# Re-timed software pipeline of the attention phase: new issue slots for score, key, value and probability products, a four-deep probability buffer, and shared storage for the clearing rows

A Trainium2 kernel in raw Bass, reviewed for correctness before it was run.

## The reference

~~~python
import numpy as np
import jax
import jax.numpy as jnp
def _softmax(x, axis=-1):
    return jax.nn.softmax(x, axis=axis)
def _gelu(x):
    return jax.nn.gelu(x, approximate=True)
def _silu(x):
    return jax.nn.silu(x)
def _sigmoid(x):
    return jax.nn.sigmoid(x)
def _layernorm(x, axis=-1, eps=1e-05):
    m = jnp.mean(x, axis=axis, keepdims=True)
    v = jnp.var(x, axis=axis, keepdims=True)
    return (x - m) / jnp.sqrt(v + eps)
def _scatter_add(tgt, idx, src, axis=0):
    return tgt.at[idx].add(src)
def _segment_sum(src, seg, n):
    return jax.ops.segment_sum(src, seg, n)
kernel_name = 'mk_flamingo_gated_d1_seqx_r4_19befd'
def setup_inputs(seed: int=0):
    np.random.seed(seed)
    _w = jnp.asarray
    def _rec_inputs():
        import jax
        import jax.numpy as jnp
        _rk = jax.random.key(seed)
        x = -0.0003929 + 0.9999 * jax.random.normal(jax.random.fold_in(_rk, 1), (8, 112, 256), jnp.float32)
        _lenS = 112 - jax.random.randint(jax.random.fold_in(_rk, 7), (8,), 0, max(1, 112 // 4) + 1, jnp.int32)
        _lenS2 = 375 - jax.random.randint(jax.random.fold_in(_rk, 8), (8,), 0, max(1, 375 // 4) + 1, jnp.int32)
        _ctx_768P = jax.random.normal(jax.random.fold_in(_rk, 11), (8, 16, 192), jnp.float32)
        _ctx_768c = jax.random.dirichlet(jax.random.fold_in(_rk, 511), 0.3 * jnp.ones((16,), jnp.float32), (8, 375))
        _ctx_768t = jnp.einsum('bsk,bkd->bsd', _ctx_768c, _ctx_768P)
        _ctx_768t = _ctx_768t * jax.lax.rsqrt(jnp.mean(jnp.square(_ctx_768t)) + 1e-12) * 0.953939
        ctx_768 = 2.09791e-05 + 1.00001 * (_ctx_768t + 0.3 * jax.random.normal(jax.random.fold_in(_rk, 611), (8, 375, 192), jnp.float32))
        _g = jax.random.normal(jax.random.fold_in(_rk, 9001), (2, 1), jnp.float32)
        _g = jnp.sign(_g) * jnp.maximum(jnp.abs(_g), 1.0) + (_g == 0) * 1.0
        g_xattn = _g[0]
        g_ffn = _g[1]
        return (x, ctx_768, g_xattn, g_ffn)
    x, ctx_768, g_xattn, g_ffn = _rec_inputs()
    def _L0_xattn_setup():
        import jax, jax.numpy as jnp
        import numpy as np
        QUERY_DIM = 256
        KEY_DIM = 192
        NUM_HEADS = 16
        HEAD_DIM = QUERY_DIM // NUM_HEADS
        SCALE = HEAD_DIM ** (-0.5)
        key = jax.random.key(seed)
        ks = jax.random.split(key, 11)
        B, Nq, Nk = (4, 1024, 256)
        s_q = QUERY_DIM ** (-0.5)
        s_k = KEY_DIM ** (-0.5)
        return {'query': jax.random.normal(ks[0], (B, Nq, QUERY_DIM), jnp.float32), 'key': jax.random.normal(ks[1], (B, Nk, KEY_DIM), jnp.float32), 'value': jax.random.normal(ks[2], (B, Nk, KEY_DIM), jnp.float32), 'Wq': jax.random.normal(ks[3], (QUERY_DIM, QUERY_DIM), jnp.float32) * s_q, 'bq': jnp.zeros((QUERY_DIM,), jnp.float32), 'Wk': jax.random.normal(ks[4], (KEY_DIM, QUERY_DIM), jnp.float32) * s_k, 'bk': jnp.zeros((QUERY_DIM,), jnp.float32), 'Wv': jax.random.normal(ks[5], (KEY_DIM, QUERY_DIM), jnp.float32) * s_k, 'bv': jnp.zeros((QUERY_DIM,), jnp.float32), 'Wo': jax.random.normal(ks[6], (QUERY_DIM, QUERY_DIM), jnp.float32) * s_q, 'bo': jnp.zeros((QUERY_DIM,), jnp.float32)}
    _L0_xattn_all = _L0_xattn_setup()
    _L0_xattn_in = {k: v for k, v in _L0_xattn_all.items() if k in ('Wq', 'bq', 'Wk', 'bk', 'Wv', 'bv', 'Wo', 'bo')}
    del _L0_xattn_all
    def _L0_ffn_setup():
        import jax, jax.numpy as jnp
        import numpy as np
        H = 256
        E = 8
        B, S = (4, 512)
        key = jax.random.key(seed)
        k1, k2, k3, k4 = jax.random.split(key, 4)
        x = jax.random.normal(k1, (B, S, H), dtype=jnp.float32)
        wg = jax.random.normal(k2, (H, E), dtype=jnp.float32) * 0.02
        W = jax.random.normal(k3, (E, H, H), dtype=jnp.float32) * 0.02
        b = jax.random.normal(k4, (E, H), dtype=jnp.float32) * 0.02
        return {'x': x, 'wg': wg, 'W': W, 'b': b}
    _L0_ffn_all = _L0_ffn_setup()
    _L0_ffn_in = {k: v for k, v in _L0_ffn_all.items() if k in ('wg', 'W', 'b')}
    del _L0_ffn_all
    return {'x': x, 'ctx_768': ctx_768, 'g_xattn': g_xattn, 'g_ffn': g_ffn, 'L0_xattn_Wq': _L0_xattn_in['Wq'], 'L0_xattn_bq': _L0_xattn_in['bq'], 'L0_xattn_Wk': _L0_xattn_in['Wk'], 'L0_xattn_bk': _L0_xattn_in['bk'], 'L0_xattn_Wv': _L0_xattn_in['Wv'], 'L0_xattn_bv': _L0_xattn_in['bv'], 'L0_xattn_Wo': _L0_xattn_in['Wo'], 'L0_xattn_bo': _L0_xattn_in['bo'], 'L0_ffn_wg': _L0_ffn_in['wg'], 'L0_ffn_W': _L0_ffn_in['W'], 'L0_ffn_b': _L0_ffn_in['b']}
def reference(x, ctx_768, g_xattn, g_ffn, L0_xattn_Wq, L0_xattn_bq, L0_xattn_Wk, L0_xattn_bk, L0_xattn_Wv, L0_xattn_bv, L0_xattn_Wo, L0_xattn_bo, L0_ffn_wg, L0_ffn_W, L0_ffn_b):
    import jax
    import jax.numpy as jnp
    def _L0_xattn_ref(query, key, value, Wq, bq, Wk, bk, Wv, bv, Wo, bo):
        import jax, jax.numpy as jnp
        import numpy as np
        QUERY_DIM = 256
        KEY_DIM = 192
        NUM_HEADS = 16
        HEAD_DIM = QUERY_DIM // NUM_HEADS
        SCALE = HEAD_DIM ** (-0.5)
        B, Nq, _ = query.shape
        Nk = key.shape[1]
        q = (query @ Wq + bq).reshape(B, Nq, NUM_HEADS, HEAD_DIM).transpose(0, 2, 1, 3)
        k = (key @ Wk + bk).reshape(B, Nk, NUM_HEADS, HEAD_DIM).transpose(0, 2, 1, 3)
        v = (value @ Wv + bv).reshape(B, Nk, NUM_HEADS, HEAD_DIM).transpose(0, 2, 1, 3)
        attn = jnp.einsum('bhqd,bhkd->bhqk', q, k) * SCALE
        attn = jax.nn.softmax(attn, axis=-1)
        out = jnp.einsum('bhqk,bhkd->bhqd', attn, v)
        out = out.transpose(0, 2, 1, 3).reshape(B, Nq, QUERY_DIM)
        return out @ Wo + bo
    def _L0_ffn_ref(x, wg, W, b):
        import jax, jax.numpy as jnp
        import numpy as np
        H = 256
        E = 8
        B, S = (4, 512)
        Bb, Ss, Hh = x.shape
        Ee = wg.shape[1]
        T = Bb * Ss
        C = T // Ee
        xt = x.reshape(T, Hh)
        logits = xt @ wg
        probs = jax.nn.softmax(logits, axis=-1)
        idx = jnp.argmax(probs, axis=-1)
        mask = jax.nn.one_hot(idx, Ee, dtype=xt.dtype)
        locations = jnp.cumsum(mask, axis=0) - mask
        mask = mask * (locations < C).astype(xt.dtype)
        gate = jnp.sum(probs * mask, axis=-1)
        loc_s = jnp.sum(locations * mask, axis=-1).astype(jnp.int32)
        loc_oh = jax.nn.one_hot(loc_s, C, dtype=xt.dtype)
        dispatch = mask[:, :, None] * loc_oh[:, None, :]
        combine = gate[:, None, None] * dispatch
        exp_in = jnp.einsum('tec,th->ech', dispatch, xt)
        exp_out = jnp.einsum('ech,efh->ecf', exp_in, W) + b[:, None, :]
        out = jnp.einsum('tec,ecf->tf', combine, exp_out)
        return out.reshape(Bb, Ss, Hh)
    x = x + jnp.tanh(g_xattn[0]) * _L0_xattn_ref(_layernorm(x, axis=-1), ctx_768, ctx_768, L0_xattn_Wq, L0_xattn_bq, L0_xattn_Wk, L0_xattn_bk, L0_xattn_Wv, L0_xattn_bv, L0_xattn_Wo, L0_xattn_bo)
    x = x + jnp.tanh(g_ffn[0]) * _L0_ffn_ref(_layernorm(x, axis=-1), L0_ffn_wg, L0_ffn_W, L0_ffn_b)
    return x
_drawn_inputs = setup_inputs
def setup_inputs(seed=0):
    import zlib
    import numpy as np
    out = dict(_drawn_inputs(seed))
    spreads = {'L0_xattn_bq': (0.0, 0.417),
     'L0_xattn_bk': (0.0, 0.8),
     'L0_xattn_bv': (0.0, 0.1),
     'L0_xattn_bo': (0.0, 0.1)}
    factors = {'L0_ffn_b': 8.0}
    for name, (base, spread) in spreads.items():
        noise = np.random.default_rng([zlib.crc32(name.encode()), seed]).standard_normal(out[name].shape)
        drawn = base * np.exp(spread * noise) if base else spread * noise
        out[name] = jnp.asarray(drawn.astype(out[name].dtype))
    for name, factor in factors.items():
        out[name] = (out[name] * factor).astype(out[name].dtype)
    return out
~~~

## The kernel before

This version passed the check below.

Parts that the change does not touch are left out, as marked.

~~~python
from contextlib import ExitStack
import numpy as np
import concourse.bass as bass
from concourse import mybir
F32 = mybir.dt.float32
BF16 = mybir.dt.bfloat16
I32 = mybir.dt.int32
ALU = mybir.AluOpType
ACT = mybir.ActivationFunctionType
AX = mybir.AxisListType
B, NQ, D = 8, 112, 256
NK, DC = 375, 192
H, HD = 16, 16
E, CAP = 8, 112
SLOTS = E * CAP
EPS = 1e-5
SCALE = HD ** -0.5
REST = DC - 128
CHUNKS = [(0, 128), (128, 128), (256, NK - 256)]
NCH = len(CHUNKS)
G = H // 4
UNITS = G * NCH
K_PART = (0, 0, 0, 1, 1, 2)
Q_PART = (0, 1, 2, 0, 1, 0)
STEP = 8
MAXROW = len(K_PART)
TWO_ONES = float(np.array([0x3F803F80], np.uint32).view(np.float32)[0])
FAR = 4096
KR = 3
VR = 2
TURN = 12
S_AT = 0
HEADS = ((0,), (1,), (2, 3), (4,), (5, 6), (7,), (8,), (9,), (10, 11), (12, 13), (14,), (15,))
K_AT, K_STEPS = -12, 3
KE_AT = (-10, -8)
KSPLIT_AT = (-9, -7)
LAY_AT = -7
V_AT, V_STEPS = 6, 5
VE_AT = (10, 11)
V_LATE = 6
SPLITMAX_AT, MAXT_AT, MROW_AT = 12, 13, 14
T_AT, PV_AT = 17, 18
XBO_AT = (22, 34, 46, 58, 70, 82, 94, 100)
CTX_AT = -22
CLEAR_AT, EXPERTS_AT = (42, 54), (55, 67, 79, 91)
NORM_AT, WO_AT, ADD_AT = (29, 30, 32), 33, 34
LN_AT, X2T_AT, LG_AT = 36, 39, 40
END = TURN * (B - 1) + PV_AT + UNITS
QG = ((0, 1), (1, 2), (2, 5), (5, 8))
GATHERED = 6
ROUTE0_AT, PLACE0_AT, ASSIGN0_AT = 104, 105, 106
LN6_AT, X2T6_AT, LG6_AT = 107, 110, 111
ROW = 2 * D + 2
X1, GATE, TOKEN = D, 2 * D, 2 * D + 1
def at(s, offset, length=TURN):
    b, n = divmod(s - offset, TURN)
    return (b, n) if 0 <= b < B and n < length else None
def head_of(b, n):
    return (2 * n if n < H // 2 else 2 * n - H + 1) if b == 0 else n
def units_at(s, offset):
    if not (found := at(s, offset)):
        return []
    b, n = found
    if b == B - 1:
        return [(b, n)]
    return [(b, n), (b, n + 1)] if n % 2 == 0 else []
def k_at(s, offset, third, length=1):
    if 0 <= s - third < length:
        return 2, s - third
    found = at(s, offset, length)
    return found if found and found[0] > 2 else None
def v_at(s, offset, length):
    found = at(s, offset, length)
    if found and found[0] in (0, B - 1):
        found = None
    late = at(s, offset + V_LATE, length)
    return late if late and late[0] == B - 1 else found
def v_block(c, h):
    return (8 + h, 32 + h, h if h < 8 else 16 + h)[c]
def build(nc, x, ctx, gx, gf, wq, wk, wv, bqkv, wo, bo, wg, wT, be, out):
    slots = nc.dram_tensor("slots", (SLOTS, ROW), F32).ap()
    out_rows = out.rearrange("b n d -> (b n) d")
    out_v = out.rearrange("b n d -> n b d")
    with ExitStack() as stack:
        def sb(name, shape, dt=F32):
            return stack.enter_context(nc.sbuf_tensor(name, shape, dt))
        def sem(name):
            return stack.enter_context(nc.semaphore(name))
        wq_sb = sb("wq_sb", [128, 2, D])
        wk_sb = sb("wk_sb", [128, 2, D])
        wv_sb = sb("wv_sb", [128, 2, D])
        wo_sb = sb("wo_sb", [128, 2, D])
        bqkv_sb = sb("bqkv_sb", [128, 6])
        bq_sb, bk_sb, bv_sb = bqkv_sb[:, 0:2], bqkv_sb[:, 2:4], bqkv_sb[:, 4:6]
        bo_sb = sb("bo_sb", [NQ, D])
        wg_sb = sb("wg_sb", [128, 2, E])
        be8 = sb("be8", [E, D])
        gate_sb = sb("gate_sb", [NQ, 2])
        tanh_sb = sb("tanh_sb", [NQ, 2])
        ident = sb("ident", [128, 128])
        ident_b = sb("ident_b", [NQ, NQ], BF16)
        before = sb("before", [NQ, NQ], BF16)
        every = sb("every", [NQ, NQ], BF16)
        expert_no = sb("expert_no", [NQ, B, E])
        empty = sb("empty", [CAP, ROW])
        x_sb = sb("x_sb", [NQ, B, D])
        rows = sb("rows", [NQ, B, ROW])
        ctx_sb = sb("ctx_sb", [128, B, 2, NK])
        xin = ctx_sb[0:CAP, :, :, :].rearrange("p b c n -> p (b c n)")[:, 0:E * ROW]\
            .rearrange("p (e r) -> p e r", e=E)
        early = sb("early", [128, 5888])
        xn = early[0:NQ, 0:B * D].rearrange("p (b d) -> p b d", b=B)
        xnT = early[:, 2048:2048 + 2 * B * NQ].rearrange("p (c n) -> p c n", c=2)
        rest_q = early[:, 3840:3840 + 2 * B * NQ]
        bv_wide = early[:, 5632:5632 + 2 * NQ].rearrange("p (g n) -> p g n", g=2)
        wT_sb = early[:, 0:E * 2 * D].rearrange("p (e c d) -> p e c d", e=E, c=2)
        xinT = early[:, 4096:4096 + E * 2 * CAP].rearrange("p (e c n) -> p e c n", e=E, c=2)
        parts_q = sb("parts_q", [128, 3, 2 * B * NQ], BF16)
        res = sb("res", [CAP, E, D])
        half = sb("half", [NQ, B])
        ve1 = sb("ve1", [NQ, B])
        ve2 = sb("ve2", [NQ, B])
        st1 = sb("st1", [NQ, B, 6])
        mv1 = sb("mv1", [NQ, B, 2])
        rs1 = sb("rs1", [NQ, B])
        parts_k = sb("parts_k", [128, 2, 3, 2, NK], BF16)
        kf = sb("kf", [128, 2, 2, NK])
        q6 = sb("q6", [128, H * B * NQ], BF16)
        k6_flat = sb("k6", [128, KR, H * NK + 16], BF16)
        v_sb = sb("v_sb", [128, VR, NCH * H, 32])
        nmax = sb("nmax", [NQ, 2, H])
        mrest = sb("mrest", [NQ, H])
        mparts = sb("mparts", [NQ, 3, H], BF16)
        mrows = sb("mrows", [3 * H, NQ], BF16)
        prob = sb("prob", [128, 3, 4 * NQ])
        table = sb("table", [128, 1])
        pvT = sb("pvT", [128, NQ * G])
        rden = sb("rden", [128, NQ * G // 32])
        onT = sb("onT", [128, NQ * 2])
        onorm = sb("onorm", [128, 2, NQ])
        st2 = sb("st2", [NQ, B, 6])
        mv2 = sb("mv2", [NQ, B, 2])
        rs2 = sb("rs2", [NQ, B])
        x2T = sb("x2T", [128, 2, 2, NQ])
        lg = sb("lg", [NQ, B, E])
        lmax = sb("lmax", [NQ, B])
        hit = sb("hit", [NQ, B, E])
        cand = sb("cand", [NQ, B, E])
        idx = sb("idx", [NQ, B])
        maskb = sb("maskb", [NQ, B, E], BF16)
        shifted = sb("shifted", [NQ, B, E])
        expd = sb("expd", [NQ, B, E])
        esum = sb("esum", [NQ, B])
        own = sb("own", [NQ, B, E])
        place = sb("place", [NQ, B])
        first = sb("first", [NQ, B])
# ... lines 157 to 162 left out
        last = q6[0:NQ, 0:4 * D].bitcast(F32).rearrange("p (t d) -> p t d", t=2)
        be_sb = k6_flat[0:CAP, 5 % KR, 0:2 * E * D].bitcast(F32).rearrange("p (e d) -> p e d", e=E)
        sc = [stack.enter_context(nc.psum_tensor(f"sc{i}", [128, 512], F32)) for i in range(2)]
        stp = [stack.enter_context(nc.psum_tensor(f"stp{i}", [128, 512], F32)) for i in range(2)]
        pj = [stack.enter_context(nc.psum_tensor(f"pj{i}", [128, 512], F32)) for i in range(2)]
        pv = stack.enter_context(nc.psum_tensor("pv", [128, 512], F32))
        misc = stack.enter_context(nc.psum_tensor("misc", [128, 512], F32))
# ... lines 170 to 287 left out
        def _(sp):
# ... lines 289 to 336 left out
            for s in range(END):
# ... lines 338 to 348 left out
                if s == 13:
                    load_ctx(3)
                    lay_q(2)
                if (found := at(s, CTX_AT, 1)) and found[0] > 3:
                    load_ctx(found[0])
                if s == 30:
                    lay_q(3)
                if s in CLEAR_AT:
                    sp.wait_ge(s_empty, 1)
                    for e in range(4 * CLEAR_AT.index(s), 4 * CLEAR_AT.index(s) + 4):
                        sp.dma_start(slots[e * CAP:(e + 1) * CAP, :], empty[:, :]).then_inc(s_cleared, 16)
                if s in EXPERTS_AT:
                    for e in range(2 * EXPERTS_AT.index(s), 2 * EXPERTS_AT.index(s) + 2):
                        load_expert(e)
                if s == 90:
                    sp.wait_ge(s_st, UNITS * 6)
                    sp.dma_start(be_sb, be.partition_broadcast(CAP)).then_inc(s_be, 16)
                    sp.dma_start(be8[:, :], be).then_inc(s_be8, 16)
                if s == 96:
                    sp.wait_ge(s_x1, GATHERED)
                    sp.dma_start(out_v[:, 0:GATHERED, :], rows[:, 0:GATHERED, X1:X1 + D]).then_inc(s_outx, 16)
            sp.wait_ge(s_scat, 16 * GATHERED)
            for e in range(E):
                sp.dma_start(xin[:, e, :], slots[e * CAP:(e + 1) * CAP, :]).then_inc(s_xin[e], 16)
            for t in range(2):
                sp.wait_ge(s_densed, 4 * (t + 1))
                sp.wait_ge(s_beTe, t + 1)
                sp.dma_start(out[GATHERED + t, :, :], last[:, t, :]).then_inc(s_outl, 16)
        @block.tensor
        def _(pe):
            def turn_xn(g):
                lo, hi = QG[g]
                if g < len(QG) - 1:
                    pe.wait_ge(s_xn, hi)
                else:
                    pe.wait_ge(s_xn3, hi - lo)
                for c, bank in ((0, misc), (1, pv)):
# ... lines 386 to 389 left out
            def project_q(g, m):
# ... lines 391 to 395 left out
                for c in range(2):
                    mm = pe.matmul(stp[m][:, 0:(hi - lo) * NQ], wq_sb[:, c, m * 128:(m + 1) * 128],
                                   xnT[:, c, lo * NQ:hi * NQ], start=(c == 0), stop=(c == 1))
                mm.then_inc(s_q, 1)
            def project_k(b, n):
                if b == 0 and n != 1:
                    pe.wait_ge(s_ctx0[n // 2], 16)
                    pe.wait_ge(s_wk[n // 2], 16)
                if b > 0 and n == 0:
                    pe.wait_ge(s_ctx[b], 16)
                if n < 2:
# ... lines 407 to 412 left out
                    pe.matmul(pj[n][:, 0:NK], wk_sb[:, 0, n * 128:(n + 1) * 128],
                              ctx_sb[:, b, 0, :], start=True, stop=False)
                else:
                    for m in range(2):
                        rows_in = slice(m * REST, (m + 1) * REST)
                        pe.matmul(pj[m][:, 0:NK], wk_sb[rows_in, 1, m * 128:(m + 1) * 128],
                                  ctx_sb[rows_in, b, 1, :], start=False, stop=True,
                                  tile_position=(m * REST, 0)).then_inc(s_k, 1)
            def project_v(b, n):
                def keys(c, rows_in, part):
                    k0, kn = CHUNKS[c]
                    return ctx_sb[rows_in, b, part, k0:k0 + kn]
                bank = sc if b == 0 else pj
                half = D // 2
                kn = CHUNKS[2][1]
                if n < 2 and b > 0:
                    newest = min(b + 1, B - 1)
                    pe.wait_ge(s_kf, 2 * (newest - 1) + n + 1)
# ... lines 431 to 438 left out
                if n == 3:
                    for c in range(2):
                        pe.matmul(bank[c][0:kn, 0:half], keys(2, slice(0, 128), 0),
                                  wv_sb[:, 0, c * half:(c + 1) * half], start=True, stop=False)
                if n == 4:
                    for c in range(2):
                        rows_in = slice(c * REST, (c + 1) * REST)
                        pe.matmul(bank[c][0:kn, 0:half], keys(2, rows_in, 1),
                                  wv_sb[rows_in, 1, c * half:(c + 1) * half], start=False, stop=True,
                                  tile_position=(c * REST, 0)).then_inc(s_v, 1)
            def scores(b, n):
                h = head_of(b, n)
                if b == 0 and n in (0, H // 2):
                    pe.wait_ge(s_k0laid[n // (H // 2)], 16 * len(K_PART))
                if b > 0 and n == 0:
                    pe.wait_ge(s_klaid[b % 2], 16 * len(K_PART) * ((b + 1) // 2))
                for g, (lo, _) in enumerate(QG):
                    if b == lo and n == 0:
                        pe.wait_ge(s_qlaid[g], 16 * len(Q_PART))
                if H * b + n < 2:
                    pe.wait_ge(s_ve, n + 1)
                else:
                    pe.wait_ge(s_max, H * b + n - 1)
                pe.matmul(sc[n % 2][0:NQ, 0:NK], q_heads(b)[:, h, :], k6_flat[:, b % KR, h * NK:(h + 1) * NK],
                          start=True, stop=True).then_inc(s_sc, 1)
            def scores_T(b, n):
                g, c = divmod(n, NCH)
                if n == 0:
                    pe.wait_ge(s_mrow, 16 * (b + 1))
                if b == 0 and n == 0:
                    pe.wait_ge(s_qrest, 2 * len(QG))
                for j in range(4):
                    h = 4 * g + j
                    k0 = h * NK + CHUNKS[c][0]
                    mm = pe.matmul(stp[n % 2][:, j * NQ:(j + 1) * NQ],
                                   k6_flat[:, b % KR, k0:k0 + 128], q_heads(b)[:, h, :],
                                   start=True, stop=True)
                mm.then_inc(s_st, 1)
            def probs_v(b, n):
                g, c = divmod(n, NCH)
                kn = CHUNKS[c][1]
                if n == 0:
                    pe.wait_ge(s_ve, 2 * b + 2)
                if n == 0 and b > 0:
                    pe.wait_ge(s_pvt, b)
                if n == 0 and b == 0:
                    pe.wait_ge(s_vones, 1)
                pe.wait_ge(s_p, UNITS * b + n + 1)
                for j in range(4):
                    mm = pe.matmul(pv[32 * j:32 * j + 32, g * NQ:(g + 1) * NQ],
                                   v_sb[0:kn, b % VR, v_block(c, 4 * g + j), :],
                                   prob[0:kn, n % 3, j * NQ:(j + 1) * NQ],
                                   start=(c == 0), stop=(c == NCH - 1), tile_position=(0, 32 * j))
                if n == UNITS - 1:
                    mm.then_inc(s_pv, 1)
            def turn_bv():
                pe.wait_ge(s_wo, 16)
                pe.wait_ge(s_bvw, 1)
                pe.wait_ge(s_mrows, 1)
                for g in range(2):
                    mm = pe.matmul(misc[0:NQ, 0:D], bv_wide[:, g, :], wo_sb[:, g, :],
                                   start=(g == 0), stop=(g == 1))
                mm.then_inc(s_bvo, 1)
            def turn_max(b):
                pe.wait_ge(s_mp, b + 1)
                if b == 0:
                    pe.wait_ge(s_identb, 1)
                    pe.wait_ge(s_xnTe, 2 * len(QG))
                if b == 1:
                    pe.wait_ge(s_bvt, 1)
                if b >= 2:
                    pe.wait_ge(s_x1, b - 1)
                pe.matmul(misc[0:3 * H, 0:NQ], mparts[:, :, :].rearrange("p j h -> p (j h)"),
                          ident_b[:, :], start=True, stop=True).then_inc(s_mT, 1)
            def through_wo(b):
                pe.wait_ge(s_on, b + 1)
                if b == 0:
                    pe.wait_ge(s_mrows, 2)
                else:
                    pe.wait_ge(s_lge, b)
                for g in range(2):
# ... lines 520 to 553 left out
            def dense(t, p):
# ... lines 555 to 559 left out
                if n == 7:
                    for i, bank in enumerate(pj):
                        pe.wait_ge(s_densed, 5 + i)
                        for c in range(2):
                            mm = pe.matmul(bank[0:NQ, 0:D], x2T[:, (GATHERED + t) % 2, c, :],
                                           wT_sb[:, 2 * p + i, c, :], start=(c == 0), stop=(c == 1))
                        mm.then_inc(s_dense, 1)
                    return
                for c in range(2):
                    mm = pe.matmul(dense_bank[p][0:NQ, 0:2 * D], x2T[:, (GATHERED + t) % 2, c, :],
                                   wT_sb[:, 2 * p:2 * p + 2, c, :], start=(c == 0), stop=(c == 1))
                mm.then_inc(s_dense, 1)
# ... lines 572 to 579 left out
            def turn_xin(e):
# ... lines 581 to 587 left out
                for c in range(2):
                    mm = pe.transpose(stp[e % 2][:, c * CAP:(c + 1) * CAP],
                                      xin[:, e, c * 128:(c + 1) * 128], ident[0:CAP, 0:CAP])
                mm.then_inc(s_xinT, 1)
            def product(e):
# ... lines 593 to 595 left out
                if e >= 2:
                    pe.wait_ge(s_res, e - 1)
                for c in range(2):
                    mm = pe.matmul((misc, pv)[e % 2][0:CAP, 0:D], xinT[:, e, c, :],
                                   wT_sb[:, e, c, :], start=(c == 0), stop=(c == 1))
                mm.then_inc(s_y, 1)
            project_k(0, 0)
            project_k(0, 1)
            pe.wait_ge(s_ident, 1)
            turn_xn(0)
            project_k(0, 2)
            pe.wait_ge(s_wq, 16)
            for m in range(2):
                project_q(0, m)
            for n in range(K_STEPS):
                project_k(1, n)
            turn_xn(1)
            pe.wait_ge(s_wv, 16)
            for n in range(V_STEPS):
                project_v(0, n)
            for s in range(END):
                for found in units_at(s, T_AT):
                    scores_T(*found)
                if (found := at(s, S_AT)):
                    for h in HEADS[found[1]][:1]:
                        scores(found[0], h)
                if found := k_at(s, K_AT, 6, K_STEPS):
                    project_k(*found)
                if found := v_at(s, V_AT, V_STEPS):
                    project_v(*found)
                if s in (0, 1):
                    project_q(1, s)
                if s in (2, 10):
                    turn_xn(2 if s == 2 else 3)
                if s in (4, 5):
                    project_q(2, s - 4)
                if s in (12, 13):
                    project_q(3, s - 12)
                if (found := at(s, S_AT)):
                    for h in HEADS[found[1]][1:]:
                        scores(found[0], h)
                if found := at(s, WO_AT, 1):
                    through_wo(found[0])
                if found := at(s, MAXT_AT, 1):
                    turn_max(found[0])
                if s == 20:
                    turn_bv()
                if (found := at(s, X2T_AT, 1)) and found[0] < GATHERED:
                    turn_xn2(found[0])
                if (found := at(s, LG_AT, 1)) and found[0] < GATHERED:
                    logits(found[0])
                if s == X2T6_AT:
                    turn_xn2(GATHERED)
                if s == LG6_AT:
                    logits(GATHERED)
                if s == PLACE0_AT:
                    places(0, 0, GATHERED)
                for found in units_at(s, PV_AT):
                    probs_v(*found)
            pe.wait_ge(s_wT, 16 * E)
            dense(0, 0)
            places(1, GATHERED, GATHERED + 1)
            dense(0, 1)
            through_wo(B - 1)
            dense(0, 2)
            turn_share(0)
            dense(0, 3)
            choose_bias(0)
            turn_xn2(B - 1)
            logits(B - 1)
            dense(1, 0)
            dense(1, 1)
            places(2, B - 1, B)
            turn_xin(0)
            turn_xin(1)
            pe.wait_ge(s_lge, B)
            product(0)
            turn_share(1)
            for e in range(2, E):
# ... lines 675 to 682 left out
        def _(act):
# ... lines 684 to 689 left out
            def k_hi(b, m):
                act.wait_ge(s_k, 2 * b + m + 1)
                if b == 2 and m == 0:
                    for half_laid in s_k0laid:
                        act.wait_ge(half_laid, 16 * len(K_PART))
                if b > 2 and m == 0:
                    act.wait_ge(s_klaid[b % 2], 16 * len(K_PART) * ((b - 1) // 2))
                nc.scalar.activation(parts_k[:, b % 2, 0, m, :], pj[m][:, 0:NK], ACT.Identity,
# ... lines 698 to 711 left out
            def q_hi(g, m):
                lo, hi = QG[g]
                act.wait_ge(s_q, 2 * g + m + 1)
                nc.scalar.activation(parts_q[:, 0, q_half(g, m)], stp[m][:, 0:(hi - lo) * NQ],
                                     ACT.Identity, bias=bq_sb[:, m:m + 1]).then_inc(s_qhi, 1)
            def q_mid(g, m):
                act.wait_ge(s_qrest, 2 * g + m + 1)
                leave(parts_q[:, 1, q_half(g, m)], rest_q[:, q_half(g, m)], s_qmid)
            def leave_v(b, c):
                act.wait_ge(s_v, 2 * b + 2)
                if b == 0:
                    kn = CHUNKS[2][1]
                    nc.scalar.activation(v_sb[0:kn, 0, 24 * c:24 * c + 8, 0:HD],
                                         sc[c][0:kn, 0:8 * HD].rearrange("p (k d) -> p k d", d=HD), ACT.Copy)
                    leave(v_sb[:, 0, 24 * c + 8:24 * c + 24, 0:HD],
                          sc[c][:, 8 * HD:24 * HD].rearrange("p (k d) -> p k d", d=HD), s_ve)
                else:
                    leave(v_sb[:, b % VR, 24 * c:24 * c + 24, 0:HD],
                          pj[c][:, 0:24 * HD].rearrange("p (k d) -> p k d", d=HD), s_ve)
            def leave_x2T(b):
                act.wait_ge(s_x2T, b + 1)
                leave(x2T[:, b % 2, :, :].rearrange("p c n -> p (c n)"), misc[:, 0:2 * NQ], s_x2Te)
# ... lines 734 to 762 left out
            for m in range(2):
                q_hi(0, m)
            for m in range(2):
                k_mid(0, m)
            act.wait_ge(s_qzero[0], 1)
            act.wait_ge(s_qhi, 2)
            lay_first_q(0)
            for m in range(2):
                q_mid(0, m)
            act.wait_ge(s_qmid, 2)
            lay_first_q(1)
            leave_xnT(1)
            k_hi(1, 0)
            k_copy(1, 0)
            for c in range(2):
                leave_v(0, c)
            k_hi(1, 1)
            k_copy(1, 1)
            act.wait_ge(s_gate, 32)
            nc.scalar.activation(tanh_sb[:, :], gate_sb[:, :], ACT.Tanh).then_inc(s_tanh, 1)
            for s in range(END):
                for b, n in units_at(s, T_AT):
                    kn = CHUNKS[n % NCH][1]
                    act.wait_ge(s_st, UNITS * b + n + 1)
                    nc.scalar.activation(prob[0:kn, n % 3, :], stp[n % 2][0:kn, 0:4 * NQ],
                                         ACT.Exp, scale=SCALE).then_inc(s_p, 1)
                for m in range(2):
                    if found := k_at(s, KE_AT[m], 8 + m):
                        k_hi(found[0], m)
                        k_copy(found[0], m)
                for c in range(2):
                    if found := v_at(s, VE_AT[c], 1):
                        leave_v(found[0], c)
                if s in (1, 5, 13):
                    for m in range(2):
                        q_hi((1, 5, 13).index(s) + 1, m)
                if s in (2, 10):
                    leave_xnT(2 if s == 2 else 3)
                if s in (3, 6, 14):
                    for m in range(2):
                        q_mid((3, 6, 14).index(s) + 1, m)
                if found := at(s, MAXT_AT, 1):
                    b, _ = found
                    act.wait_ge(s_mT, b + 1)
                    if b > 0:
                        act.wait_ge(s_mrow, 16 * b)
                    leave(mrows[:, :], misc[0:3 * H, 0:NQ], s_mrows)
                    if b == 0:
                        act.wait_ge(s_mrows, 1)
                        act.dma_start(q_heads(0)[MAXROW:MAXROW + 3 * STEP:STEP, :, :], mrows[:, :])\
                           .then_inc(s_mrow, 16)
                if (found := at(s, X2T_AT, 1)) and found[0] < GATHERED:
                    leave_x2T(found[0])
                if (found := at(s, LG_AT, 1)) and found[0] < GATHERED:
                    leave_logits(found[0])
                if s == X2T6_AT:
                    leave_x2T(GATHERED)
                if s == LG6_AT:
                    leave_logits(GATHERED)
                if s == ROUTE0_AT:
                    router_exp(0, 0, GATHERED)
            def leave_shareT(t):
                act.wait_ge(s_shareT, t + 1)
                leave(shareT[:, t, :], share_bank[t], s_shareTe)
            def leave_xinT(e):
                act.wait_ge(s_xinT, e + 1)
                leave(xinT[:, e, :, :].rearrange("p c n -> p (c n)"), stp[e % 2][:, 0:2 * CAP], s_xinTe)
            router_exp(1, GATHERED, GATHERED + 1)
            leave_shareT(0)
            leave_x2T(B - 1)
            leave_logits(B - 1)
            router_exp(2, B - 1, B)
            leave_xinT(0)
            leave_xinT(1)
            leave_shareT(1)
# ... lines 838 to 840 left out
        def _(dve):
# ... lines 842 to 862 left out
            def q_rest(g, m):
                lo, hi = QG[g]
                dve.wait_ge(s_qhi, 2 * g + m + 1)
                nc.vector.scalar_tensor_tensor(rest_q[:, q_half(g, m)], stp[m][:, 0:(hi - lo) * NQ],
                                               bq_sb[:, m:m + 1], parts_q[:, 0, q_half(g, m)],
                                               ALU.add, ALU.subtract).then_inc(s_qrest, 1)
            def take_max(b, n):
                h = head_of(b, n)
                dve.wait_ge(s_sc, H * b + n + 1)
                if b >= 2 and n == 0:
                    dve.wait_ge(s_mp, b - 1)
                nc.vector.tensor_reduce(nmax[:, b % 2, h:h + 1], sc[n % 2][0:NQ, 0:NK], axis=AX.X,
# ... lines 875 to 905 left out
            def route(n, lo, hi):
# ... lines 907 to 925 left out
                link(nc.vector.reciprocal(esum[:, lo:hi], esum[:, lo:hi]))
                nc.vector.tensor_scalar(rows[:, lo:hi, GATE], esum[:, lo:hi], tanh_sb[:, 1:2], None,
                                        ALU.mult)
            def count(n, lo, hi):
# ... lines 930 to 934 left out
            def assign(n, lo, hi):
                nc.vector.tensor_scalar(first[:, lo:hi], idx[:, lo:hi], float(E), float(CAP),
                                        ALU.add, ALU.mult)
                count(n, lo, hi)
                nc.vector.tensor_scalar(lost[:, lo:hi], place[:, lo:hi], float(CAP), float(FAR),
                                        ALU.is_ge, ALU.mult)
                link(nc.vector.tensor_tensor(slotf[:, lo:hi], first[:, lo:hi], place[:, lo:hi], ALU.add))
                nc.vector.tensor_tensor(slot[:, lo:hi], slotf[:, lo:hi], lost[:, lo:hi], ALU.add)\
                    .then_inc(s_slot, 1)
            def weigh(t):
                b = GATHERED + t
                count(t + 1, b, b + 1)
                link(nc.vector.tensor_scalar(kept[:, t:t + 1], place[:, b:b + 1], float(CAP),
                                             rows[:, b, GATE:GATE + 1], ALU.is_lt, ALU.mult))
                nc.vector.tensor_scalar(share[:, t, :], maskb[:, b, :], kept[:, t:t + 1], None, ALU.mult)\
                    .then_inc(s_share, 1)
                dve.wait_ge(s_share, t + 1)
# ... lines 952 to 955 left out
            def add_dense(t, p):
# ... lines 957 to 961 left out
                link(nc.vector.scalar_tensor_tensor(last[:, t, :], one, share[:, t, 2 * p:2 * p + 1],
                                                    last[:, t, :] if p else rows[:, GATHERED + t, X1:X1 + D],
                                                    ALU.mult, ALU.add))
                if n == 7:
# ... lines 966 to 977 left out
            dve.wait_ge(s_x[1], 16)
            statistics(1, 2)
            dve.wait_ge(s_bias, 16)
            for m in range(2):
                k_rest(0, m)
            for m in range(2):
                q_rest(0, m)
            for m in range(2):
                k_lo(0, m)
            normalise(1, 2)
            dve.wait_ge(s_x[2], 16)
            statistics(2, 5)
            statistics(5, 8)
            normalise(2, 5)
            for s in range(END):
                if (found := at(s, NORM_AT[0], 1)) and found[0] < B - 1:
                    turn_pv(found[0])
                if found := at(s, NORM_AT[1], 1):
                    divide(found[0])
                if found := at(s, NORM_AT[2], 1):
                    turn_back(found[0])
                if found := at(s, ADD_AT, 1):
                    add_x(found[0])
                if s == LN6_AT:
                    normalise_2(GATHERED)
                if found := at(s, S_AT):
                    for h in HEADS[found[1]]:
                        take_max(found[0], h)
                if s in (2, 6, 14):
                    for m in range(2):
                        q_rest((2, 6, 14).index(s) + 1, m)
                if s == 17:
                    nc.vector.tensor_copy(bv_wide[:, :, :], bv_sb.unsqueeze(2).to_broadcast([128, 2, NQ]))\
                        .then_inc(s_bvw, 1)
                if s == 20:
                    dve.wait_ge(s_tanh, 1)
                    dve.wait_ge(s_bo, 16)
                    dve.wait_ge(s_bvo, 1)
                    nc.vector.tensor_tensor(bo_sb[:, :], misc[0:NQ, 0:D], bo_sb[:, :], ALU.add)\
                        .then_inc(s_bvt, 1)
                    dve.wait_ge(s_bvt, 1)
                    nc.vector.tensor_scalar(bo_sb[:, :], bo_sb[:, :], tanh_sb[:, 0:1], None, ALU.mult)\
                        .then_inc(s_tbo, 1)
                if s == ROUTE0_AT:
                    route(0, 0, GATHERED)
                if s == ASSIGN0_AT:
                    assign(0, 0, GATHERED)
            route(1, GATHERED, GATHERED + 1)
            turn_pv(B - 1)
            divide(B - 1)
# ... lines 1028 to 1047 left out
            for e in range(E):
# ... lines 1049 to 1051 left out
                dve.wait_ge(s_y, e + 1)
                nc.vector.scalar_tensor_tensor(res[:, e, :], (misc, pv)[e % 2][0:CAP, 0:D],
                                               xin[:, e, GATE:GATE + 1], xin[:, e, X1:X1 + D],
                                               ALU.mult, ALU.add).then_inc(s_res, 1)
# ... lines 1056 to 1060 left out
        def _(pool):
            link = Chain(pool, s_pchain)
            def rstd(g):
                lo, hi = QG[g]
                pool.wait_ge(s_stat, g + 1)
                link(nc.gpsimd.tensor_scalar(ve1[:, lo:hi], mv1[:, lo:hi, 1], EPS, None, ALU.add))
                nc.gpsimd.tensor_tensor(rs1[:, lo:hi], ve1[:, lo:hi], half[:, lo:hi], ALU.pow)\
                    .then_inc(s_rstd, 1)
# ... lines 1069 to 1073 left out
            def rstd_2(b):
                pool.wait_ge(s_stat2, b + 1)
                link(nc.gpsimd.tensor_scalar(ve2[:, b:b + 1], mv2[:, b:b + 1, 1], EPS, None, ALU.add))
                nc.gpsimd.tensor_tensor(rs2[:, b:b + 1], ve2[:, b:b + 1], half[:, b:b + 1], ALU.pow)\
                    .then_inc(s_rstd2, 1)
# ... lines 1079 to 1108 left out
            def scatter(b):
                nc.gpsimd.indirect_dma_start(
                    slots, bass.IndirectOffsetOnAxis(ap=slot[:, b:b + 1], axis=0), rows[:, b, :],
                    None, bounds_check=SLOTS - 1, oob_is_err=False).then_inc(s_scat, 16)
            link(nc.gpsimd.memset(ident[:, :], 0.0))
            nc.gpsimd.affine_select(out=ident[:, :], in_=ident[:, :], compare_op=ALU.not_equal,
# ... lines 1115 to 1140 left out
            def more_constants():
                link(nc.gpsimd.memset(empty[:, :], 0.0))
                nc.gpsimd.iota(empty[:, TOKEN:TOKEN + 1].bitcast(I32), pattern=[[0, 1]], base=FAR,
                               channel_multiplier=0).then_inc(s_empty, 1)
                nc.gpsimd.iota(rows[:, :, TOKEN].bitcast(I32), pattern=[[NQ, B]], base=0,
# ... lines 1146 to 1185 left out
            for e in range(E):
                pool.wait_ge(s_res, e + 1)
                nc.gpsimd.indirect_dma_start(
                    out_rows, bass.IndirectOffsetOnAxis(
                        ap=xin[:, e, TOKEN:TOKEN + 1].bitcast(I32), axis=0), res[:, e, :],
                    None, bounds_check=B * NQ - 1, oob_is_err=False).then_inc(s_out, 16)
            pool.wait_ge(s_out, 16 * E)
            pool.wait_ge(s_outl, 32)
def kernel(x, ctx_768, g_xattn, g_ffn, L0_xattn_Wq, L0_xattn_bq, L0_xattn_Wk, L0_xattn_bk,
# ... lines 1195 to 1224 left out
    args = [nc.dram_tensor(n, a.shape, mybir.dt.from_np(a.dtype), kind="ExternalInput").ap()
            for n, a in arrays.items()]
    args.append(nc.dram_tensor("out", (B, NQ, D), F32, kind="ExternalOutput").ap())
# ... lines 1228 to 1230 left out
~~~

## The change

The change rearranges when each engine's work is issued inside a 12-step turn. Heads get three positions per step, key and value projections move to chosen slots, and the last batch's values are projected in steps 94 to 98. Probability-times-value products are issued four units at a time, so the tensor engine switches operand kind less often, and `prob` grows from three slots to four to hold such a group. The space comes from `empty`, which becomes a view of `res`, since clearing the slots ends before any result is written.

~~~diff
--- before.py
+++ after.py
@@ -29,23 +29,26 @@
 KR = 3
 VR = 2
 TURN = 12
 S_AT = 0
-HEADS = ((0,), (1,), (2, 3), (4,), (5, 6), (7,), (8,), (9,), (10, 11), (12, 13), (14,), (15,))
-K_AT, K_STEPS = -12, 3
-KE_AT = (-10, -8)
-KSPLIT_AT = (-9, -7)
-LAY_AT = -7
-V_AT, V_STEPS = 6, 5
-VE_AT = (10, 11)
-V_LATE = 6
+HEADS = (((), (), ()), ((0, 1), (), ()), ((2,), (), ()), ((3,), (), ()), ((), (4,), (5,)), ((6, 7), (), ()),
+         ((), (), ()), ((8, 9), (), ()), ((), (), (10, 11)), ((12,), (), ()), ((13,), (), ()), ((14, 15), (), ()))
+K_STEPS, V_STEPS = 3, 5
+K_AT, K_SLOTS = -11, {0: (0,), 3: (1, 2)}
+K2_SLOTS = {6: (0,), 7: (1,), 8: (2,)}
+KE_AT = (-8, -7)
+KSPLIT_AT = (-7, -6)
+LAY_AT = -6
+V_AT, V_SLOTS = 6, {0: (0,), 2: (1, 2), 4: (3,), 6: (4,)}
+VE_AT = 13
+LAST_V_SLOTS, LAST_VE_AT = {94: (0,), 96: (1, 2), 97: (3,), 98: (4,)}, 99
 SPLITMAX_AT, MAXT_AT, MROW_AT = 12, 13, 14
 T_AT, PV_AT = 17, 18
 XBO_AT = (22, 34, 46, 58, 70, 82, 94, 100)
 CTX_AT = -22
-CLEAR_AT, EXPERTS_AT = (42, 54), (55, 67, 79, 91)
-NORM_AT, WO_AT, ADD_AT = (29, 30, 32), 33, 34
-LN_AT, X2T_AT, LG_AT = 36, 39, 40
+CLEAR_AT, EXPERTS_AT = (40, 52), (64, 76, 88, 100)
+NORM_AT, WO_AT, ADD_AT = (29, 30, 31), 32, 35
+LN_AT, X2T_AT, LG_AT = 36, 40, 41
 END = TURN * (B - 1) + PV_AT + UNITS
 QG = ((0, 1), (1, 2), (2, 5), (5, 8))
 GATHERED = 6
 ROUTE0_AT, PLACE0_AT, ASSIGN0_AT = 104, 105, 106
@@ -56,26 +59,37 @@
     b, n = divmod(s - offset, TURN)
     return (b, n) if 0 <= b < B and n < length else None
 def head_of(b, n):
     return (2 * n if n < H // 2 else 2 * n - H + 1) if b == 0 else n
-def units_at(s, offset):
-    if not (found := at(s, offset)):
+def turned_at(s):
+    if not (found := at(s, T_AT)):
         return []
     b, n = found
     if b == B - 1:
         return [(b, n)]
     return [(b, n), (b, n + 1)] if n % 2 == 0 else []
+def products_at(s):
+    if not (found := at(s, PV_AT)):
+        return []
+    b, n = found
+    if b == B - 1:
+        return [(b, n)]
+    return [(b, n + i) for i in range(-2, 2)] if n % 4 == 2 else []
 def k_at(s, offset, third, length=1):
     if 0 <= s - third < length:
         return 2, s - third
     found = at(s, offset, length)
     return found if found and found[0] > 2 else None
-def v_at(s, offset, length):
-    found = at(s, offset, length)
-    if found and found[0] in (0, B - 1):
-        found = None
-    late = at(s, offset + V_LATE, length)
-    return late if late and late[0] == B - 1 else found
+def key_steps(s):
+    if s in K2_SLOTS:
+        return [(2, n) for n in K2_SLOTS[s]]
+    found = at(s, K_AT)
+    return [(found[0], n) for n in K_SLOTS.get(found[1], ())] if found and found[0] > 2 else []
+def value_steps(s):
+    if s in LAST_V_SLOTS:
+        return [(B - 1, n) for n in LAST_V_SLOTS[s]]
+    found = at(s, V_AT)
+    return [(found[0], n) for n in V_SLOTS.get(found[1], ())] if found and 0 < found[0] < B - 1 else []
 def v_block(c, h):
     return (8 + h, 32 + h, h if h < 8 else 16 + h)[c]
 def build(nc, x, ctx, gx, gf, wq, wk, wv, bqkv, wo, bo, wg, wT, be, out):
     slots = nc.dram_tensor("slots", (SLOTS, ROW), F32).ap()
@@ -101,9 +115,8 @@
         ident_b = sb("ident_b", [NQ, NQ], BF16)
         before = sb("before", [NQ, NQ], BF16)
         every = sb("every", [NQ, NQ], BF16)
         expert_no = sb("expert_no", [NQ, B, E])
-        empty = sb("empty", [CAP, ROW])
         x_sb = sb("x_sb", [NQ, B, D])
         rows = sb("rows", [NQ, B, ROW])
         ctx_sb = sb("ctx_sb", [128, B, 2, NK])
         xin = ctx_sb[0:CAP, :, :, :].rearrange("p b c n -> p (b c n)")[:, 0:E * ROW]\
@@ -116,8 +129,9 @@
         wT_sb = early[:, 0:E * 2 * D].rearrange("p (e c d) -> p e c d", e=E, c=2)
         xinT = early[:, 4096:4096 + E * 2 * CAP].rearrange("p (e c n) -> p e c n", e=E, c=2)
         parts_q = sb("parts_q", [128, 3, 2 * B * NQ], BF16)
         res = sb("res", [CAP, E, D])
+        empty = res[:, :, :].rearrange("p e d -> p (e d)")[:, 0:ROW]
         half = sb("half", [NQ, B])
         ve1 = sb("ve1", [NQ, B])
         ve2 = sb("ve2", [NQ, B])
         st1 = sb("st1", [NQ, B, 6])
@@ -131,9 +145,9 @@
         nmax = sb("nmax", [NQ, 2, H])
         mrest = sb("mrest", [NQ, H])
         mparts = sb("mparts", [NQ, 3, H], BF16)
         mrows = sb("mrows", [3 * H, NQ], BF16)
-        prob = sb("prob", [128, 3, 4 * NQ])
+        prob = sb("prob", [128, 4, 4 * NQ])
         table = sb("table", [128, 1])
         pvT = sb("pvT", [128, NQ * G])
         rden = sb("rden", [128, NQ * G // 32])
         onT = sb("onT", [128, NQ * 2])
@@ -486,9 +500,9 @@
                 pe.wait_ge(s_p, UNITS * b + n + 1)
                 for j in range(4):
                     mm = pe.matmul(pv[32 * j:32 * j + 32, g * NQ:(g + 1) * NQ],
                                    v_sb[0:kn, b % VR, v_block(c, 4 * g + j), :],
-                                   prob[0:kn, n % 3, j * NQ:(j + 1) * NQ],
+                                   prob[0:kn, n % 4, j * NQ:(j + 1) * NQ],
                                    start=(c == 0), stop=(c == NCH - 1), tile_position=(0, 32 * j))
                 if n == UNITS - 1:
                     mm.then_inc(s_pv, 1)
             def turn_bv():
@@ -613,28 +627,31 @@
             pe.wait_ge(s_wv, 16)
             for n in range(V_STEPS):
                 project_v(0, n)
             for s in range(END):
-                for found in units_at(s, T_AT):
+                for found in turned_at(s):
                     scores_T(*found)
-                if (found := at(s, S_AT)):
-                    for h in HEADS[found[1]][:1]:
-                        scores(found[0], h)
-                if found := k_at(s, K_AT, 6, K_STEPS):
-                    project_k(*found)
-                if found := v_at(s, V_AT, V_STEPS):
-                    project_v(*found)
+                heads = at(s, S_AT)
+                if heads:
+                    for h in HEADS[heads[1]][0]:
+                        scores(heads[0], h)
+                for b, n in key_steps(s):
+                    if n < 2:
+                        project_k(b, n)
+                for b, n in value_steps(s):
+                    if n in (0, 1, 3):
+                        project_v(b, n)
                 if s in (0, 1):
                     project_q(1, s)
                 if s in (2, 10):
                     turn_xn(2 if s == 2 else 3)
                 if s in (4, 5):
                     project_q(2, s - 4)
                 if s in (12, 13):
                     project_q(3, s - 12)
-                if (found := at(s, S_AT)):
-                    for h in HEADS[found[1]][1:]:
-                        scores(found[0], h)
+                if heads:
+                    for h in HEADS[heads[1]][1]:
+                        scores(heads[0], h)
                 if found := at(s, WO_AT, 1):
                     through_wo(found[0])
                 if found := at(s, MAXT_AT, 1):
                     turn_max(found[0])
@@ -649,9 +666,18 @@
                 if s == LG6_AT:
                     logits(GATHERED)
                 if s == PLACE0_AT:
                     places(0, 0, GATHERED)
-                for found in units_at(s, PV_AT):
+                if heads:
+                    for h in HEADS[heads[1]][2]:
+                        scores(heads[0], h)
+                for b, n in key_steps(s):
+                    if n == 2:
+                        project_k(b, n)
+                for b, n in value_steps(s):
+                    if n in (2, 4):
+                        project_v(b, n)
+                for found in products_at(s):
                     probs_v(*found)
             pe.wait_ge(s_wT, 16 * E)
             dense(0, 0)
             places(1, GATHERED, GATHERED + 1)
@@ -780,29 +806,31 @@
             k_copy(1, 1)
             act.wait_ge(s_gate, 32)
             nc.scalar.activation(tanh_sb[:, :], gate_sb[:, :], ACT.Tanh).then_inc(s_tanh, 1)
             for s in range(END):
-                for b, n in units_at(s, T_AT):
+                for b, n in turned_at(s):
                     kn = CHUNKS[n % NCH][1]
                     act.wait_ge(s_st, UNITS * b + n + 1)
-                    nc.scalar.activation(prob[0:kn, n % 3, :], stp[n % 2][0:kn, 0:4 * NQ],
+                    nc.scalar.activation(prob[0:kn, n % 4, :], stp[n % 2][0:kn, 0:4 * NQ],
                                          ACT.Exp, scale=SCALE).then_inc(s_p, 1)
+                if (found := at(s, X2T_AT, 1)) and found[0] < GATHERED:
+                    leave_x2T(found[0])
                 for m in range(2):
                     if found := k_at(s, KE_AT[m], 8 + m):
                         k_hi(found[0], m)
                         k_copy(found[0], m)
-                for c in range(2):
-                    if found := v_at(s, VE_AT[c], 1):
-                        leave_v(found[0], c)
+                if ((found := at(s, VE_AT, 1)) and 0 < found[0] < B - 1) or s == LAST_VE_AT:
+                    for c in range(2):
+                        leave_v(found[0] if found else B - 1, c)
                 if s in (1, 5, 13):
                     for m in range(2):
                         q_hi((1, 5, 13).index(s) + 1, m)
                 if s in (2, 10):
                     leave_xnT(2 if s == 2 else 3)
                 if s in (3, 6, 14):
                     for m in range(2):
                         q_mid((3, 6, 14).index(s) + 1, m)
-                if found := at(s, MAXT_AT, 1):
+                if found := at(s, MAXT_AT + 1, 1):
                     b, _ = found
                     act.wait_ge(s_mT, b + 1)
                     if b > 0:
                         act.wait_ge(s_mrow, 16 * b)
@@ -810,11 +838,9 @@
                     if b == 0:
                         act.wait_ge(s_mrows, 1)
                         act.dma_start(q_heads(0)[MAXROW:MAXROW + 3 * STEP:STEP, :, :], mrows[:, :])\
                            .then_inc(s_mrow, 16)
-                if (found := at(s, X2T_AT, 1)) and found[0] < GATHERED:
-                    leave_x2T(found[0])
-                if (found := at(s, LG_AT, 1)) and found[0] < GATHERED:
+                if (found := at(s, LG_AT + 1, 1)) and found[0] < GATHERED:
                     leave_logits(found[0])
                 if s == X2T6_AT:
                     leave_x2T(GATHERED)
                 if s == LG6_AT:
@@ -995,15 +1021,16 @@
                 if found := at(s, NORM_AT[1], 1):
                     divide(found[0])
                 if found := at(s, NORM_AT[2], 1):
                     turn_back(found[0])
+                if found := at(s, S_AT):
+                    for heads in HEADS[found[1]]:
+                        for h in heads:
+                            take_max(found[0], h)
                 if found := at(s, ADD_AT, 1):
                     add_x(found[0])
                 if s == LN6_AT:
                     normalise_2(GATHERED)
-                if found := at(s, S_AT):
-                    for h in HEADS[found[1]]:
-                        take_max(found[0], h)
                 if s in (2, 6, 14):
                     for m in range(2):
                         q_rest((2, 6, 14).index(s) + 1, m)
                 if s == 17:
~~~

## The check

The check is the build for the chip, then a run in the instruction-level simulator with its race detector on. The run must end, and the outputs must be finite and agree with the reference within bounds. The ways it can end:

A. it passes
B. a data race: two accesses to the same memory (SBUF, PSUM or DRAM) that nothing orders, a PSUM bank conflict among them
C. a semaphore race: a wait that different increments can meet, or an increment or clear that is not ordered with a wait and can change what the wait sees
D. deadlock or hang: instructions wait on each other for ever, whether the build finds the cycle, the simulator stops, or the run times out
E. NaN or inf turns up in an output or on the way
F. wrong values: finite, but they differ from the reference by more than the check allows
G. a read of memory that was never written or still holds another tile's data, or an access out of bounds
H. the build refuses the kernel: no space, an operand or instruction that the hardware rules do not allow, or a check of the builder such as low-precision accumulation
I. the chip stops the program with an error

## The review, before the run

**PSUM `stp[0]`, `stp[1]` (least trusted).** PE writes these banks in `scores_T(b, n)`. ACT reads them in the `ACT.Exp` activation after `act.wait_ge(s_st, UNITS * b + n + 1)`, and increments `s_p`. Unit n+2 reuses unit n's bank, so PE must know that exp n is over before it issues scores_T n+2.

`scores_T` has only two waits, both at n == 0: `s_mrow`, and `s_qrest` for batch 0. It never waits on `s_p`. The only PE wait on `s_p` shown is `pe.wait_ge(s_p, UNITS * b + n + 1)` in `probs_v`.

- Old order: T0 T1 (s=17), P0 P1 (18), T2 T3 (19). P0 and P1 waited for `s_p` 1 and 2, and so guarded the banks for T2 and T3.
- New order: `products_at` fires at n % 4 == 2, so it is T0 T1 (17), T2 T3 (19), P0..P3 (20). T2 follows T0 with no `probs_v` between. The same happens for T6 T7 (23) and T10 T11 (27), in batches 0 to 6.

Another wait might order them by accident. For batch 0, PE issues these between T1 and T2:
- s=17: `scores(1,6)` and `scores(1,7)` wait for `s_max` 21 and 22. These come from DVE, up to `take_max(1,5)` at step 16, and carry nothing from ACT at step 17.
- s=18: no heads. `project_v(1,0)` waits for `s_kf` >= 3, which counts as `k_copy(2,0)`, issued by ACT at step 8, well before exp 0. The hidden rest of `project_v` is most likely its matmuls.

In later batches `project_v(b,0)` at phase 6 waits for the m=0 key copy of phase 4. That copy precedes the exps of phase 5 in ACT's stream. The m=1 copy would follow them, but `project_v(b,1)` is at phase 8, after T2 T3. Nothing orders exp 0's read of `stp[0]` before T2's write.

**`prob`, four slots.** Exp n+4 waits for `s_st` of T n+4, and PE issues T4 at s=21, after P0..P3 at 20. Writes into a reused slot are ordered. The indices `n % 4` agree on ACT and PE.

**Batch 7.** Both lists issue single units: T0 (101), T1 P0 (102), T2 P1 (103). T2 follows P0, so its banks are safe.

**`pv`.** P(b,8..11) is at 28+12b, `turn_pv` at 29+12b, and P(b+1,0) waits on `s_pvt`. Safe.

**`sc`.** Every head 0..15 appears once and in increasing order in `HEADS`. DVE flattens the same tuples. `s_max >= H*b+n-1` protects the bank. Safe.

**`pj`, `v_sb`.** V(b) is issued from phase 6 to phase 0 and left at 13+12b, then K(b+2) starts on PE. That relies on hidden waits that the old order also needed. V(7) starts at 94, after P(6,0) at 92 waited for `s_ve` 14, so V(6) has left `pj`. `leave_v(7)` follows `s_v`, issued after P(5). Safe.

**`misc`.** turn_max(b+2) at 37+12b waits for `s_x1`; its ACT copy is at 38, turn_xn2(b) at 40, logits at 41, their copy at 42. through_wo waits for `s_lge`. The chain keeps its order, with some waits hidden.

**`empty` over `res`.** `empty` is 514 of 2048 columns. The first `res` write waits for `s_y`, behind `s_xin` and `s_scat`, and scatter should wait for the clears. Safe if so.

**Hang.** PE's waits in P0..P3 need exps 0..3, whose `scores_T` are issued earlier. ACT's moved `leave_x2T` and value copies wait only on PE work of the same or an earlier step. No cycle found.

**Build, space, reads.** Dropping `empty` frees 2056 bytes per partition and the extra `prob` slot takes 1792. Views and dtypes are legal. exp reads `0:kn` rows and PE reads the same `0:kn`.

**Numerics.** The arithmetic is unchanged. Wrong scores would come only from T2 overwriting unread T0.

A 1%, no: A 6%, B 86%, C 1%, D 3%, E 0.5%, F 2%, G 0.5%, H 1%, I 0%

Forecast: B

## The result

The version failed with a data race.

~~~text
PsumBankConflict: PSUM bank conflict (core 0): Activation READ(stp0) and the earlier PE WRITE(stp0) both use PSUM bank 2, partitions 0-31, and nothing orders them: the earlier instruction is PE instruction #90 and engine Activation is only synchronized with PE instructions through #79. Two engines may not access one 2048-byte PSUM bank within the same 32-partition quadrant at the same time, reads included and whether or not their bytes overlap (here partitions 0-127 on PE and 0-127 on Activation): the bank is one single-ported RAM per partition and the hardware does not arbitrate. On trn2 the NEFF runs to completion and NRT reports TRAINIUM_NC_ERROR_TYPE_PSUM_COLLISION (NRT_EXEC_COMPLETED_WITH_ERR, code 1004), a colliding read can return corrupted data and a colliding Activation or DVE write is mostly dropped; measured for every pairing of a PE write, an Activation read or write and a DVE read or write in one block, clean across quadrants and across banks. Order the two with a semaphore wait, or put them on different banks. (neuron-cc's scheduler fences such pairs, in a pass concourse does not run; Tile serializes the accesses to each PSUM bank.)
Prior Instruction I-395 :  PE Matmult out=[dt.float32@stp0_set+336:[[512, 128], [1, 112]]] in=[dt.bfloat16@q6_set+336:[[14336, 128], [1, 112]], dt.bfloat16@k6_set+1381:[[18048, 128], [1, 128]]] start_tensor_calc=True stop_tensor_calc=True tile_size=(128, 128) tile_position=(0, 0)  update:S[scoresT_in_psum]++1
Current Instruction I-1938 : ACT Activation wait:S[scoresT_in_psum]>=1 out=[dt.float32@prob_set:[[1792, 128], [1, 448]]] in=[dt.float32@stp0_set:[[512, 128], [1, 448]], 0, 0.25, 0] func=ActivationFunctionType.Exp  update:S[probs_ready]++1
~~~

## The repair

A later version passed the same check. Against the failing version:

~~~diff
--- before.py
+++ after.py
@@ -475,18 +475,20 @@
                     pe.wait_ge(s_max, H * b + n - 1)
                 pe.matmul(sc[n % 2][0:NQ, 0:NK], q_heads(b)[:, h, :], k6_flat[:, b % KR, h * NK:(h + 1) * NK],
                           start=True, stop=True).then_inc(s_sc, 1)
             def scores_T(b, n):
                 g, c = divmod(n, NCH)
                 if n == 0:
                     pe.wait_ge(s_mrow, 16 * (b + 1))
                 if b == 0 and n == 0:
                     pe.wait_ge(s_qrest, 2 * len(QG))
+                if UNITS * b + n >= 2:
+                    pe.wait_ge(s_p, UNITS * b + n - 1)
                 for j in range(4):
                     h = 4 * g + j
                     k0 = h * NK + CHUNKS[c][0]
                     mm = pe.matmul(stp[n % 2][:, j * NQ:(j + 1) * NQ],
                                    k6_flat[:, b % KR, k0:k0 + 128], q_heads(b)[:, h, :],
                                    start=True, stop=True)
                 mm.then_inc(s_st, 1)
             def probs_v(b, n):
                 g, c = divmod(n, NCH)
~~~

## Why

The fault lies on the two `stp` banks, and it comes from a wait that was not written for that purpose. PE fills `stp[n % 2]` in `scores_T(b, n)`. ACT empties it in the `ACT.Exp` activation, after `act.wait_ge(s_st, UNITS * b + n + 1)`, and that activation increments `s_p`. Unit n+2 returns to the bank of unit n, so PE must know that exp n is over.

In the failing version `scores_T` waits only at n == 0, on `s_mrow` and, for batch 0, `s_qrest`. Neither counts the exps. The bank was guarded, as far as the printed code shows, through `probs_v`, by `pe.wait_ge(s_p, UNITS * b + n + 1)`, and only as long as products 0 and 1 stood between scores_T 1 and scores_T 2 in PE's stream.

Before the change, both lists came from `units_at`, in pairs except in batch 7. PE issued T0 T1 at step 17, P0 P1 at 18 and T2 T3 at 19. P0 and P1 waited for `s_p` 1 and 2, which covered both banks.

The change gives the products their own list. In batches 0 to 6 `products_at` returns units only at `n % 4 == 2`, four at a time. PE now issues T0 T1 at 17, T2 T3 at 19 and P0 to P3 at 20. Between T1 and T2 stand `scores(1, 6)` and `scores(1, 7)`, which wait on `s_max`, and `project_v(1, 0)`, whose shown wait is on `s_kf`. None of these shows that exp 0 has finished. By the same count units 2, 3, 6, 7, 10 and 11 of batches 0 to 6 lose this guard; whether an unprinted wait, such as one in `project_k` at step 25 + 12b before units 10 and 11, still orders some of them is not shown. Batch 7 keeps single units, with P0 before T2.

The tool's message fits this count. The prior matmul writes `stp0_set+336`, which is j = 3 at 112 columns per head. Its `k6_set+1381` is 3 * 375 + 256, so h = 3 and chunk 2. That is the last matmul of scores_T unit 2 (`b % KR` = 0, and `q6_set+336` fits batch 0). The current instruction waits for `S[scoresT_in_psum]>=1` and writes `prob_set` at offset 0, so it is exp 0. A wait for 1 is met by unit 0's increment and says nothing about unit 2's write. The tool saw that write come first, with ACT synchronized with PE only through #79 while the write is #90.

The repair is one hunk. For every unit U = `UNITS * b + n` from 2 on, `pe.wait_ge(s_p, UNITS * b + n - 1)` stands before the matmuls. ACT's exps run in unit order with one increment each, so U - 1 means exp U-2 is complete. Because `UNITS` is 12, an even number, unit U-2 used the same bank across batch ends too.

This is a cure and does not merely silence the check: the overwrite cannot start until the read has ended. It adds no cycle, as the passing run confirms: exp U-2 needs scores_T U-2, which precedes scores_T U on PE. The repaired version passed with the new slots, the four-slot `prob` and `empty` inside `res` all kept, so none of those needed undoing.

The printed message names one conflict. It does not show which of the other units that lost this guard would also have collided, or how far the outputs would have been off.

## On a chip

Yes, on the evidence of the code and the Trainium skill's page "PSUM — Partial Sum Buffer": a TensorE write and a ScalarE read that meet on one bank and quadrant raise `PSUM_COLLISION`, the run ends with status 1004, and the read mostly gets wrong data. Even without a cycle-exact meeting, nothing stops unit 2's scores from replacing unit 0's before the exp reads them, which would give wrong probabilities. No chip run is shown, so how often it would strike is not known.

## The review in hindsight

The forecast was right, in the letter and in the pair of instructions. The step that decided it was to list every wait inside `scores_T`, find none on `s_p`, and then write PE's order before and after: "New order: `products_at` fires at n % 4 == 2, so it is T0 T1 (17), T2 T3 (19), P0..P3 (20)." That showed the old guard had been a wait belonging to another routine.

The second useful step was to look for an accidental order through the work between T1 and T2. The review put numbers on `s_max` 21 and 22 and `s_kf` >= 3, and found that neither reaches exp 0. It marked the unprinted part of `project_v` as an assumption, and the run bore that out. The check of batch 7, where P0 still comes before T2, was also sound. The tool named unit 2's write to `stp0` and exp 0's read, just the pair the review had named.

## What to carry to other kernels

When a change regroups or delays one kind of work in an engine's stream, list for each PSUM bank the wait that proves its last reader is done, and see in which routine that wait stands. If it belongs to the work being moved, the bank can lose its guard even though no line about the bank changed. Put the wait for the reader at the writer, with a count for the unit that last used the bank, as the repair does. Deepening the buffer after the reader (`prob`, from three to four) does not deepen the PSUM pair before it.
